# A change to a kernel

A Trainium2 kernel in raw Bass. Each change is traced through the code before it is run; then its result is given, and at the end why.

## The kernel

This version passes the check below. Parts that the changes do not touch are left out, as marked.

~~~python
from contextlib import ExitStack
import concourse.bass as bass
from concourse import mybir
P = 128
ALU = mybir.AluOpType
ACT = mybir.ActivationFunctionType
AX = mybir.AxisListType
F32 = mybir.dt.float32
F32R = mybir.dt.float32r
BF16 = mybir.dt.bfloat16
I32 = mybir.dt.int32
U32 = mybir.dt.uint32
MAGIC = 12582912.0
def moe_ffn(nc, x, xT, condT, rms, wg, wgb, gg, ggb, w, b1, b2, b3, fwT, fbias, out):
    T, H = x.shape
    E = wg.shape[1]
    M = b1.shape[1]
    NB = condT.shape[1]
    G = condT.shape[0]
    C = T // P
    HK, MK = H // P, M // P
    WE = HK * M + MK * M + MK * H
    W2O, W3O = HK * M, HK * M + MK * M
    NT = (2 * T + E * (P - 1)) // P
    DUMMY = 2 * T
    CW = C * E
    SB = T // NB
    assert C * 2 == NB and SB * 2 == P and HK == 2 and MK == 4
    with ExitStack() as ctx:
        def sb(name, shape, dt=F32):
            return ctx.enter_context(nc.sbuf_tensor(name, shape, dt))
        def sem(name):
            return ctx.enter_context(nc.semaphore(name))
        pair_rows = nc.dram_tensor("pair_rows", [2 * T + 2 * P, H], F32, kind="Internal").ap()
        CH = 512
        EC = WE // CH
        RING = 3
        SLOT = 2 * WE
# ... lines 39 to 41 left out
        slots = [nc.alloc_sbuf_tensor_at(f"slot{n}", [P, SLOT], F32, offset=ring_at + n * SLOT * 4)
                 for n in range(RING)]
        def slot_words(n, words):
            return slots[n][:, 0:words]
# ... lines 46 to 56 stand in the diff
        CG = 4
        NG = C // CG
        scratch = stage[:, WE:WE + 4 * CG * H]
        q16 = [scratch[:, n * CG * H // 2:(n + 1) * CG * H // 2].bitcast(BF16) for n in range(2)]
        qT = [scratch[:, (n + 2) * CG * H // 2:(n + 3) * CG * H // 2].bitcast(BF16) for n in range(2)]
        res = [scratch[:, (n + 2) * CG * H:(n + 3) * CG * H] for n in range(2)]
        taken = [0]
        def tmp(words):
            taken[0] += words
            assert taken[0] <= scratch.shape[1]
            return scratch[:, taken[0] - words:taken[0]]
        take_now = [sb(f"take_now{n}", [P, 1], I32) for n in range(2)]
        put_now = [sb(f"put_now{n}", [P, 1], I32) for n in range(2)]
        rows = [sb(f"rows{n}", [P, H]) for n in range(2)]
        xt = [sb(f"xt_{n}", [P, H], F32R) for n in ("rounded", "rest")]
        h1 = sb("h1", [P, M])
        h2 = sb("h2", [P, M])
        h1T = [[sb(f"h1T{b}_{n}", [P, M], F32R) for n in ("rounded", "rest")] for b in range(2)]
        h2T = [[sb(f"h2T{b}_{n}", [P, M], F32R) for n in ("rounded", "rest")] for b in range(2)]
        small = sb("small", [P, 21 * C])
        gate_in = sb("gate_in", [P, 2 * P])
        y = [sb(f"y{n}", [P, H]) for n in range(2)]
        b1_b = sb("b1_b", [P, E * M])
        b2_b = sb("b2_b", [P, E * M])
        b3_b = sb("b3_b", [P, E * H])
        ident = sb("ident", [P, P])
        ident16 = sb("ident16", [P, P], BF16)
        ones16 = rows[0][:, 0:P // 2].bitcast(BF16)
        ones32 = sb("ones32", [P, P])
        earlier = rows[1][:, 0:P // 2].bitcast(BF16)
# ... lines 87 to 95 stand in the diff
        rms_sb = y[0][:, 0:HK]
        wg_sb = gate_in[:, 0:HK * E].rearrange("p (k e) -> p k e", k=HK)
        wgf = gate_in[:, HK * E:2 * HK * E].rearrange("p (k e) -> p k e", k=HK)
        condT_sb = gate_in[0:G, P:P + NB]
        gg_sb = y[0][0:G, 1 * E:2 * E]
        wgb_sb = y[0][0:NB, 2 * E:3 * E]
        ggb_sb = y[0][0:NB, 3 * E:4 * E]
        gb = y[0][0:NB, 4 * E:5 * E]
        gb_col = sb("gb_col", [NB, CW])
        sumsq = small[:, 12 * C:13 * C]
        mean_sq = small[:, 13 * C:14 * C]
        root = small[:, 14 * C:15 * C]
        rs = small[:, 15 * C:16 * C]
        tmp_c = small[:, 16 * C:17 * C]
        zero = sb("zero", [P, 1])
        prob = tmp(CW)
        rest = tmp(CW)
        t8 = tmp(CW)
        is_first = tmp(CW)
        is_second = tmp(CW)
        chosen16 = tmp(CW // 2).bitcast(BF16)
        top = small[:, 17 * C:18 * C]
        first = small[:, 18 * C:19 * C]
        second = small[:, 19 * C:20 * C]
        which = sb("which", [P, 2, C])
        pair_w = sb("pair_w", [P, 2, C])
# ... lines 122 to 136 stand in the diff
        tile_e = sb("tile_e", [P, NT], I32)
        tile_start = tmp(NT)
        pace = tmp(NT)
        pace_i = sb("pace_i", [P, NT + 1], I32)
        experts_i = sb("experts_i", [P, NT + 1], I32)
        low_done_f = sb("low_done_f", [P, 1])
        low_done_i = sb("low_done_i", [P, 1], I32)
        low_done = sb("low_done", [P, 1], I32)
        tab = tmp(2 * NT)
        tab_k = tmp(NT)
        tab_v = tmp(NT)
        tab_x = tmp(NT)
        take_row = sb("take_row", [P, NT], I32)
        put_row = sb("put_row", [P, NT], I32)
        fw_sb = h1
        fw_pos = h2
        fw_q = sb("fw_q", [P, HK, H], BF16)
        fb_b = sb("fb_b", [P, H])
        fsum = sb("fsum", [P, 1])
# ... lines 156 to 161 left out
        i_inv = sb("i_inv", [P, 1])
        out_scale = sb("out_scale", [P, 1])
        magic = sb("magic", [P, 1])
        bank = [ctx.enter_context(nc.psum_tensor(f"bank{n}", [P, 512], F32)) for n in range(8)]
        p_l1, p_l2, p_l3, p_t0, p_t1, p_t2 = bank[:6]
        p_rank, p_total, p_table = bank[0], bank[1], bank[2]
        p_gate, p_small = bank[6], bank[7]
        p_qT = [bank[0], bank[1]]
        p_out = [[bank[2], bank[3]], [bank[4], bank[5]]]
        small_in = sem("small_in")
        ffn_in = sem("ffn_in")
        bias_in = sem("bias_in")
# ... lines 174 to 186 stand in the diff
        gates_done = sem("gates_done")
        sumsq_done = sem("sumsq_done")
        mean_ready = sem("mean_ready")
        root_ready = sem("root_ready")
        logits_ready = sem("logits_ready")
# ... lines 192 to 198 stand in the diff
        fsum_ready = sem("fsum_ready")
        fsum_done = sem("fsum_done")
        dma_go = sem("dma_go")
        take_set = sem("take_set")
        put_set = sem("put_set")
        gathered = [sem(f"gathered{n}") for n in range(2)]
# ... lines 205 to 210 left out
        low_in = [sem(f"low_in{n}") for n in range(4)]
        high_in = [sem(f"high_in{n}") for n in range(4)]
        res_in = sem("res_in")
        low_scaled = sem("low_scaled")
# ... lines 215 to 220 stand in the diff
        PEEL, TURNS = 4, NT + 2
        STEADY = (NT - 3 - PEEL) // 2 * 2
        def turns(eng, body):
            for i in range(PEEL):
                body(0, i)
            with eng.Fori(0, STEADY // 2) as pair:
                body(pair, PEEL)
                body(pair, PEEL + 1)
            for i in range(PEEL + STEADY, TURNS):
                body(0, i)
        def is_tile(pair, n):
            return not isinstance(pair, int) or 0 <= n < NT
        def later(pair, n, first):
            return not isinstance(pair, int) or n >= first
# ... lines 235 to 243 stand in the diff
            return ap[:, n * QC * H:(n + 1) * QC * H].rearrange("p (c h) -> p c h", c=QC)
        def token_rows(dram, first_row, n):
# ... lines 246 to 251 stand in the diff
                             ).then_inc(feat_in[n], 16)
                sp.dma_start(quarter(x_tok, n), token_rows(x, 0, n)).then_inc(tok_in[n], 16)
            def raw(e):
                sp.dma_start(stage[:, e % 2 * WE:(e % 2 + 1) * WE], w[:, e, :]).then_inc(w_in[e], 16)
            def came(e):
                sp.wait_ge(w_in[e], 16)
# ... lines 258 to 267 stand in the diff
                raw(e)
            came(E - 2)
            came(E - 1)
            low_rows = sp.value_load(low_done[0:1, 0:1], min_val=0, max_val=16 * NT)
            sp.wait_ge(scattered[0], low_rows)
            sp.wait_ge(scattered[1], low_rows)
            for n in range(4):
                sp.dma_start(quarter(y_low, n), token_rows(pair_rows, 0, n)).then_inc(low_in[n], 16)
            sp.dma_start(x_res.rearrange("p (c h) -> p c h", c=C), x.rearrange("(c p) h -> p c h", p=P)).then_inc(res_in, 16)
            sp.wait_ge(scattered[0], 16 * ((NT + 1) // 2))
            sp.wait_ge(scattered[1], 16 * (NT // 2))
            for n in range(4):
                sp.dma_start(quarter(y_high, n), token_rows(pair_rows, T, n)).then_inc(high_in[n], 16)
            out_v = out.rearrange("(g c p) h -> p g c h", p=P, c=CG)
            with sp.Fori(0, NG // 2) as turn:
                for n in range(2):
                    sp.wait_ge(res_ready, 2 * turn + n + 1)
                    sp.dma_start(out_v[:, bass.ds(2 * turn + n, 1), :, :].rearrange("p g c h -> p (g c) h"),
                                 res[n][:, :].rearrange("p (c h) -> p c h", c=CG)).then_inc(stored[n], 16)
            for n in range(2):
                sp.wait_ge(stored[n], 16 * (NG // 2))
        @block.gpsimd
        def _(pool):
            steps = [0]
            def step(ins):
                steps[0] += 1
                ins.then_inc(pool_step, 1)
                pool.wait_ge(pool_step, steps[0])
            for dst, value in ((ident, 0.0), (ident16, 0.0), (earlier, 1.0), (batch_half, 0.0), (batch_col, 0.0),
                               (ones16, 1.0), (ones32, 1.0)):
                step(nc.gpsimd.memset(dst[:, :], value))
            for m in (ident, ident16):
                step(nc.gpsimd.affine_select(out=m[:, :], in_=m[:, :], compare_op=ALU.not_equal, fill=1.0, base=0,
                                             pattern=[[-1, P]], channel_multiplier=1))
            step(nc.gpsimd.affine_select(out=earlier[:, :], in_=earlier[:, :], compare_op=ALU.is_gt, fill=0.0, base=0,
# ... lines 303 to 305 left out
            for h in range(2):
                step(nc.gpsimd.affine_select(out=batch_col[:, :], in_=batch_col[:, :], compare_op=ALU.not_equal,
                                             fill=1.0, base=-h * C, pattern=[[-1, C]], channel_multiplier=1))
            def count(out_ap, pattern, base=0, mult=0):
                return nc.gpsimd.iota(out_ap, pattern=pattern, base=base, channel_multiplier=mult,
# ... lines 311 to 320 stand in the diff
            pool.sem_inc(consts_ready, 1)
            def round_expert(e):
                nc.gpsimd.dma_start(
                    ring[:, bass.ds(e % RING * SLOT, SLOT)].rearrange("p (c s w) -> p c s w", c=EC, s=2)[:, :, 0, :],
                    w[:, bass.ds(e, 1), :].rearrange("p e (c w) -> p (e c) w", w=CH)).then_inc(rounded_in, 16)
            def split(chunk):
# ... lines 327 to 337 stand in the diff
                if later(pair, n, 2):
                    pool.wait_ge(t0_done, i - 1)
                nc.gpsimd.tensor_copy(take_now[b][:, :], take_row[:, bass.ds(i, 1)]).then_inc(take_set, 1)
                pool.wait_ge(take_set, i + 1)
                pool.sem_inc(dma_go, 1)
                nc.gpsimd.indirect_dma_start(
                    rows[b][:, :], None, x, bass.IndirectOffsetOnAxis(ap=take_now[b][:, 0:1].bitcast(U32), axis=0)
                ).then_inc(gathered[b], 16)
            def scatter(pair, n):
# ... lines 347 to 349 left out
                nc.gpsimd.tensor_copy(put_now[b][:, :], put_row[:, bass.ds(i, 1)]).then_inc(put_set, 1)
                pool.wait_ge(put_set, i + 1)
                pool.wait_ge(y_ready, i + 1)
                pool.sem_inc(dma_go, 1)
                nc.gpsimd.indirect_dma_start(
                    pair_rows, bass.IndirectOffsetOnAxis(ap=put_now[b][:, 0:1].bitcast(U32), axis=0), y[b][:, :], None
# ... lines 356 to 367 left out
            def round_next(pair, n):
                before = pool.value_load(experts_i[0:1, bass.ds(2 * pair + n, 1)], min_val=1, max_val=E)
                after = pool.value_load(experts_i[0:1, bass.ds(2 * pair + n + 1, 1)], min_val=1, max_val=E)
                with pool.If(before < after):
                    round_expert(pool.value_load(experts_i[0:1, bass.ds(2 * pair + n, 1)], min_val=1, max_val=E - 1))
# ... lines 373 to 381 left out
            pool.wait_ge(res_in, 16)
            pool.wait_ge(ffn_in, 32)
            xr = x_res.rearrange("p (c h) -> p c h", c=C)
            for n in range(4):
# ... lines 386 to 416 stand in the diff
                    act.wait_ge(t2_done, i - 1)
                    if later(pair, n, 4):
                        act.wait_ge(l3_done, i - 3)
                    nc.scalar.activation(h2T[b][0][:, :], p_t2[:, :], ACT.Relu).then_inc(h2T_rounded, 1)
                if is_tile(pair, n + 1):
                    act.wait_ge(t0_done, i + 2)
                    nc.scalar.activation(xt[0][:, :], p_t0[:, 0:H], ACT.Copy).then_inc(xt_rounded, 1)
# ... lines 424 to 429 left out
            nc.scalar.activation(xt[0][:, :], p_t0[:, 0:H], ACT.Copy).then_inc(xt_rounded, 1)
            turns(act, turn)
            for n in range(4):
                act.wait_ge(low_in[n], 16)
                for c in range(n * QC, (n + 1) * QC):
# ... lines 435 to 451 stand in the diff
            steps = [0]
            V = nc.vector
            def step(ins):
                steps[0] += 1
                ins.then_inc(vec_step, 1)
                dve.wait_ge(vec_step, steps[0])
            def by_ce(ap):
                return ap.rearrange("p (c e) -> p c e", e=E)
            def over_e(ap):
                return ap.unsqueeze(2).to_broadcast([P, C, E])
            e_of = count_e[:, :].unsqueeze(1).to_broadcast([P, C, E])
            step(V.memset(magic[:, :], -MAGIC))
# ... lines 464 to 466 left out
            dve.wait_ge(small_in, 16 * 6)
# ... lines 468 to 471 left out
            dve.wait_ge(consts_ready, 1)
            step(V.tensor_tensor(gb[:, :], p_small[0:NB, 0:E], wgb_sb[:, :], ALU.add))
            step(V.tensor_tensor(gb[:, :], gb[:, :], ggb_sb[:, :], ALU.add))
            V.tensor_tensor(gb_col[:, :].rearrange("p (c e) -> p c e", e=E),
                            gb[:, :].unsqueeze(1).to_broadcast([NB, C, E]),
                            batch_col[:, :].unsqueeze(2).to_broadcast([NB, C, E]), ALU.mult).then_inc(gb_ready, 1)
            dve.wait_ge(ffn_in, 32)
            V.tensor_reduce(fsum[:, :], fw_sb[:, :], AX.X, ALU.add, apply_absolute_value=True).then_inc(fsum_ready, 1)
            dve.wait_ge(fsum_done, 1)
            step(V.tensor_scalar(w_scale[:, :], p_small[:, 16:17], 1.0 / (H * H), None, ALU.mult))
            step(V.tensor_scalar(thr[:, 0:1], w_scale[:, :], 0.5, None, ALU.mult))
            step(V.tensor_scalar(thr[:, 1:2], w_scale[:, :], -0.5, None, ALU.mult))
            step(V.tensor_scalar(fw_pos[:, :], fw_sb[:, :], thr[:, 0:1], None, ALU.is_gt))
            step(V.scalar_tensor_tensor(fw_pos[:, :], fw_sb[:, :], thr[:, 1:2], fw_pos[:, :], ALU.is_lt, ALU.subtract))
            step(V.tensor_scalar(fw_q[:, :, :].rearrange("p k o -> p (k o)"), fw_pos[:, :], -1.0, None, ALU.mult))
            dve.wait_ge(sumsq_done, 1)
            V.tensor_scalar(mean_sq[:, :], sumsq[:, :], 1.0 / H, 1e-6, ALU.mult, ALU.add).then_inc(mean_ready, 1)
            dve.wait_ge(root_ready, 1)
            step(V.reciprocal(rs[:, :], root[:, :]))
            step(V.tensor_tensor(tmp_c[:, :], rs[:, :], rs[:, :], ALU.mult))
            step(V.tensor_tensor(tmp_c[:, :], tmp_c[:, :], mean_sq[:, :], ALU.mult))
# ... lines 493 to 516 stand in the diff
            step(V.tensor_tensor(by_ce(is_first[:, :]), e_of, over_e(which[:, 0, :]), ALU.is_equal))
            step(V.tensor_tensor(by_ce(is_second[:, :]), e_of, over_e(which[:, 1, :]), ALU.is_equal))
# ... lines 519 to 535 stand in the diff
            step(V.tensor_tensor(tot[:, :], incl[:, :], tot[:, :], ALU.subtract))
            step(V.tensor_tensor(by_ce(slot_at[:, :]), by_ce(p_rank[:, 0:CW]),
                                 tot[:, :].rearrange("p (e c) -> p c e", e=E), ALU.add))
            step(V.scalar_tensor_tensor(by_ce(slot_at[:, :]), n_tiles[:, :].unsqueeze(1).to_broadcast([P, C, E]),
# ... lines 540 to 559 stand in the diff
            step(V.tensor_reduce(tab_x[:, :], past[:, :].rearrange("p (t e) -> p t e", t=NT), AX.X, ALU.add))
            step(V.tensor_copy(tile_e[:, :], tab_x[:, :]))
            step(V.tensor_tensor(past[:, :].rearrange("p (t e) -> p t e", t=NT), past[:, :].rearrange("p (t e) -> p t e", t=NT),
                                 tile_end[:, 0:E - 1].unsqueeze(1).to_broadcast([P, NT, E - 1]), ALU.mult))
            step(V.tensor_reduce(tile_start[:, :], past[:, :].rearrange("p (t e) -> p t e", t=NT), AX.X, ALU.max))
            step(V.tensor_tensor(pace[:, :], count_t[:, :], tile_start[:, :], ALU.subtract))
            step(V.tensor_scalar(pace[:, :], pace[:, :], 1.5, float(EC), ALU.mult, ALU.min))
            step(V.memset(experts_i[:, 0:1], 1))
            step(V.tensor_scalar(experts_i[:, 1:NT + 1], tab_x[:, :], 2.0, float(E), ALU.add, ALU.min))
            step(V.tensor_scalar(tab_x[:, :], tab_x[:, :], float(EC), float(EC), ALU.mult, ALU.add))
            step(V.tensor_tensor(pace[:, :], pace[:, :], tab_x[:, :], ALU.add))
            step(V.tensor_tensor(pace[:, 0:NT - 1], pace[:, 0:NT - 1], tab_x[:, 1:NT], ALU.max))
            step(V.memset(pace_i[:, 0:1], EC))
            step(V.tensor_scalar(pace_i[:, 1:NT + 1], pace[:, :], float(EC * E), None, ALU.min))
            step(V.tensor_scalar(low_done_f[:, :], n_tiles[:, E - 1:E], 8.0, 8.0, ALU.mult, ALU.add))
            step(V.tensor_copy(low_done_i[:, :], low_done_f[:, :]))
            step(V.tensor_scalar(low_done[:, :], low_done_i[:, :], -16, None, ALU.bitwise_and))
# ... lines 577 to 579 left out
            step(V.scalar_tensor_tensor(tab_x[:, :], a, float(P), b_, ALU.mult, ALU.add))
            step(V.tensor_scalar(tab_k[:, :], a, C + 0.5, None, ALU.is_gt))
            step(V.scalar_tensor_tensor(tab_k[:, :], tab_k[:, :], -float(T), tab_x[:, :], ALU.mult, ALU.add))
            step(V.tensor_scalar(take_row[:, :], tab_k[:, :], -float(P), 0.0, ALU.add, ALU.max))
            step(V.tensor_scalar(tab_v[:, :], a, 0.5, None, ALU.is_lt))
# ... lines 585 to 590 stand in the diff
                return dve.value_load(tile_e[0:1, bass.ds(2 * pair + n, 1)], min_val=0, max_val=E - 1)
            def rest_of(dst, psum, ready, relu):
                if relu:
                    V.scalar_tensor_tensor(dst[1][:, :], psum, 0.0, dst[0][:, :].bitcast(F32),
                                           ALU.max, ALU.subtract).then_inc(ready, 1)
                else:
                    V.tensor_tensor(dst[1][:, :], psum, dst[0][:, :].bitcast(F32), ALU.subtract).then_inc(ready, 1)
            def turn(pair, n):
                i, b = 2 * pair + n, n % 2
                if is_tile(pair, n):
# ... lines 601 to 604 left out
                    V.tensor_tensor(h1[:, :], p_l1[:, :], b1_b[:, bass.ds(e * M, M)],
                                    ALU.add).then_inc(h1_ready, 1)
# ... lines 607 to 612 left out
                if is_tile(pair, n - 1):
# ... lines 614 to 617 left out
                    V.tensor_tensor(h2[:, :], p_l2[:, :], b2_b[:, bass.ds(e * M, M)],
                                    ALU.add).then_inc(h2_ready, 1)
# ... lines 620 to 622 left out
                if is_tile(pair, n - 2):
# ... lines 624 to 627 left out
                    V.tensor_tensor(y[b][:, :], p_l3[:, 0:H], b3_b[:, bass.ds(e * H, H)],
                                    ALU.add).then_inc(y_ready, 1)
            dve.wait_ge(xt_rounded, 1)
            rest_of(xt, p_t0[:, 0:H], xt_ready, False)
            turns(dve, turn)
            for n in range(4):
                dve.wait_ge(high_in[n], 16)
                dve.wait_ge(low_scaled, n + 1)
                for c in range(n * QC, (n + 1) * QC):
                    part = y_high[:, c * H:(c + 1) * H]
                    last = V.scalar_tensor_tensor(part, part, pair_w[:, 1, c:c + 1], y_low[:, c * H:(c + 1) * H],
                                                  ALU.mult, ALU.add)
                step(last)
                step(V.tensor_reduce(amax[:, n:n + 1], y_high[:, n * QC * H:(n + 1) * QC * H], AX.X, ALU.max,
                                     apply_absolute_value=True))
            V.tensor_reduce(amax1[:, :], amax[:, :], AX.X, ALU.max).then_inc(amax_ready, 1)
            dve.wait_ge(amax_T, 1)
            V.tensor_reduce(amax_row[:, :], p_small[0:1, 0:P], AX.X, ALU.max).then_inc(amax_one, 1)
            dve.wait_ge(amax_all, 1)
# ... lines 647 to 688 stand in the diff
                for c in range(n * QC, (n + 1) * QC):
                    for k in range(HK):
                        PE.matmul(p_gate[:, c * E:(c + 1) * E], x_feat[:, k, c * P:(c + 1) * P], wgf[:, k, :],
# ... lines 692 to 706 stand in the diff
            last.then_inc(tables_done, 1)
            pe.wait_ge(routed, 1)
            def expert(pair, n):
                return pe.value_load(tile_e[0:1, bass.ds(2 * pair + n, 1)], min_val=0, max_val=E - 1)
            def product(psum, lhs, chunks, width, e, first, done):
                slot_at = e % RING * SLOT
                for k in range(chunks):
                    at = 2 * CH * (first + k * width // CH) + k * width % CH
                    rounded = ring[:, bass.ds(slot_at + at, width)]
                    rest = ring[:, bass.ds(slot_at + (at + CH), width)]
                    part = [t[:, k * P:(k + 1) * P] for t in lhs]
                    PE.matmul(psum[:, 0:width], part[1], rounded, start=(k == 0), stop=False)
                    PE.matmul(psum[:, 0:width], part[0], rest, start=False, stop=False)
                    last = PE.matmul(psum[:, 0:width], part[0], rounded, start=False, stop=(k == chunks - 1))
                last.then_inc(done, 1)
            def transposes(psum, src, chunks, done):
# ... lines 723 to 725 left out
            def transpose_rows(pair, n):
                pe.wait_ge(gathered[n % 2], 16 * (pair + n // 2 + 1))
# ... lines 728 to 730 left out
            def turn(pair, n):
# ... lines 732 to 757 left out
                if is_tile(pair, n - 2):
# ... lines 759 to 762 left out
                    product(p_l3, h2T[b], MK, H, e3, W3O // CH, l3_done)
            transpose_rows(0, 0)
            turns(pe, turn)
            pe.wait_ge(amax_ready, 1)
# ... lines 767 to 773 stand in the diff
                    pe.wait_ge(qT_ready, g - 1)
                pq = p_qT[b][:, :].bitcast(BF16)
# ... lines 776 to 781 stand in the diff
                for c in range(CG):
                    for k in range(HK):
                        j = c * HK + k
                        last = PE.matmul(p_out[b][c // 2][:, (c % 2) * H:(c % 2 + 1) * H],
# ... lines 786 to 791 stand in the diff
    import numpy as np
    import concourse.bacc as bacc
    from concourse.bass_utils import run_bass_kernel_spmd
# ... lines 795 to 797 left out
    E = np_(L0_cond_W1).shape[0]
# ... lines 799 to 801 left out
    arrays = {
        "x": x_rows,
        "xT": x_rows.T,
        "condT": np_(cond_256).reshape(-1, 2, np_(cond_256).shape[-1]).transpose(2, 1, 0).reshape(np_(cond_256).shape[-1], -1),
        "rms": np_(L0_cond_rms_w).reshape(-1, 128).T,
        "wg": np_(L0_cond_wg_W), "wgb": np_(L0_cond_wg_b), "gg": np_(L0_cond_gg_W), "ggb": np_(L0_cond_gg_b),
# ... lines 808 to 819 left out
~~~

## The check

Each version is built for the chip and then run in the instruction-level simulator with its race detector on. The run must end, and the outputs must be finite and agree with the reference within bounds. A version can fail by a data race, a semaphore race, a deadlock, NaN or inf, wrong values, a read of memory that it has not written, or a refusal by the build. The simulator fills memory that was never written with NaN and refuses most reads of bytes that still belong to an earlier tile.

## Change 1, to the kernel above

~~~diff
--- before.py
+++ after.py
@@ -46,11 +46,13 @@
         x_tok = slot_words(1, C * H)
         x_feat = slot_words(2, HK * T).rearrange("p (k t) -> p k t", k=HK)
         half = C * P // 2
-        onehot_r, onehot_t = [], []
+        onehot_r, onehot_t, is_in_tile = [], [], []
         for k in range(2):
             onehot_r.append(slots[1 + k][:, 0:half].bitcast(BF16).rearrange("p (c r) -> p c r", c=C))
             onehot_t.append(slots[1 + k][:, half:half + C * NT].bitcast(BF16)
                             .rearrange("p (c v t) -> p c v t", c=C, v=2))
+            is_in_tile.append(slots[1 + k][:, half + C * NT:half + C * NT + C * NT // 2].bitcast(BF16)
+                              .rearrange("p (c t) -> p c t", c=C))
         y_low = slot_words((E - 2) % RING, C * H)
         x_res = slot_words((E - 3) % RING, C * H)
         y_high = slot_words((E - 1) % RING, C * H)
@@ -87,9 +89,8 @@
         count_r = tmp(P)
         count_t = tmp(NT)
         count_e = y[1][:, 3 * E:4 * E]
-        col_no = y[1][:, P:P + C]
+        col_no = y[1][:, P:P + 2 * C]
         part_no = sb("part_no", [P, 1])
-        full_at = small[:, 20 * C:21 * C]
         dummy_no = tmp(NT)
         batch_half = rows[0][0:NB, P:2 * P]
         batch_col = gate_in[0:NB, P // 2:P // 2 + C]
@@ -122,15 +123,11 @@
         tot = tmp(CW)
         seg = tmp(CW)
         incl = tmp(CW)
-        n_over = tmp(E * C)
         n_tiles = y[1][:, 0 * E:1 * E]
         tile_end = y[1][:, 1 * E:2 * E]
         one_e = y[1][:, 2 * E:3 * E]
         slot_at = tmp(CW)
         slot = small[:, 0 * C:2 * C].rearrange("p (k c) -> p k c", k=2)
-        slot_i = small[:, 6 * C:8 * C].bitcast(I32).rearrange("p (k c) -> p k c", k=2)
-        slot_hi = small[:, 8 * C:10 * C].bitcast(I32).rearrange("p (k c) -> p k c", k=2)
-        slot_lo = small[:, 10 * C:12 * C].bitcast(I32).rearrange("p (k c) -> p k c", k=2)
         slot_t = small[:, 2 * C:4 * C].rearrange("p (k c) -> p k c", k=2)
         slot_r = small[:, 4 * C:6 * C].rearrange("p (k c) -> p k c", k=2)
         past = tmp(NT * (E - 1))
@@ -174,13 +171,16 @@
         feat_in = [sem(f"feat_in{n}") for n in range(4)]
         tok_in = [sem(f"tok_in{n}") for n in range(4)]
         w_in = [sem(f"w_in{n}") for n in range(E)]
+        weights_ready = sem("weights_ready")
+        slots_ready = sem("slots_ready")
+        low_tiles, high_tiles = sem("low_tiles"), sem("high_tiles")
+        rows_ready = sem("rows_ready")
         raw_ready = sem("raw_ready")
         rounded_in = sem("rounded_in")
         chunks_done = sem("chunks_done")
         pool_step = sem("pool_step")
         consts_ready = sem("consts_ready")
         vec_step = sem("vec_step")
-        quant_step = sem("quant_step")
         wgf_ready = sem("wgf_ready")
         cond_done = sem("cond_done")
         gb_ready = sem("gb_ready")
@@ -192,7 +192,6 @@
         exp_done = sem("exp_done")
         chosen_ready = sem("chosen_ready")
         ranks_done = sem("ranks_done")
-        onehots_ready = sem("onehots_ready")
         onehots_p = sem("onehots_p")
         tables_done = sem("tables_done")
         routed = sem("routed")
@@ -215,6 +214,7 @@
         res_biased = sem("res_biased")
         amax_ready, amax_T, amax_one, amax_all, scales_ready = (
             sem("amax_ready"), sem("amax_T"), sem("amax_one"), sem("amax_all"), sem("scales_ready"))
+        clipped = sem("clipped")
         rounded, q_ready, qT_done, qT_ready, ffn_done, res_ready = (
             sem("rounded"), sem("q_ready"), sem("qT_done"), sem("qT_ready"), sem("ffn_done"), sem("res_ready"))
         stored = [sem(f"stored{n}") for n in range(2)]
@@ -235,9 +235,13 @@
         def groups(eng, body):
             body(0, 0)
             body(0, 1)
-            with eng.Fori(0, NG // 2 - 1) as pair:
+            with eng.Fori(0, NG // 2 - 2) as pair:
                 body(pair, 2)
                 body(pair, 3)
+            body(0, NG - 2)
+            body(0, NG - 1)
+        def is_group(pair, n):
+            return not isinstance(pair, int) or n < NG
         block = ctx.enter_context(nc.Block())
         QC = C // 4
         def quarter(ap, n):
@@ -246,6 +250,10 @@
             return dram[first_row + n * QC * P:first_row + (n + 1) * QC * P, :].rearrange("(c p) h -> p c h", p=P)
         @block.sync
         def _(sp):
+            for dst, src in ((rms_sb[:, :], rms), (wg_sb[:, :, :], wg.rearrange("(k p) e -> p k e", p=P)),
+                             (condT_sb[:, :], condT), (gg_sb[:, :], gg), (wgb_sb[:, :], wgb.partition_broadcast(NB)),
+                             (ggb_sb[:, :], ggb.partition_broadcast(NB))):
+                sp.dma_start(dst, src).then_inc(small_in, 16)
             for n in range(4):
                 sp.dma_start(x_feat[:, :, n * QC * P:(n + 1) * QC * P],
                              xT[:, n * QC * P:(n + 1) * QC * P].rearrange("(k p) t -> p k t", p=P)
@@ -258,10 +266,11 @@
                 sp.sem_inc(raw_ready, 1)
             raw(0)
             came(0)
-            sp.wait_ge(routed, 1)
-            raw(1)
             sp.wait_ge(chunks_done, EC)
             raw(2)
+            sp.wait_ge(weights_ready, 1)
+            sp.wait_ge(gathered[1], 16)
+            raw(1)
             for e in range(3, E):
                 came(e - 2)
                 sp.wait_ge(chunks_done, EC * (e - 1))
@@ -311,10 +320,9 @@
                                       allow_small_or_imprecise_dtypes=True)
             step(count(count_r[:, :], [[1, P]]))
             step(count(count_t[:, :], [[1, NT]]))
-            step(count(count_e[:, :], [[1, E]]))
-            step(count(col_no[:, :], [[1, C]], base=1))
+            step(count(count_e[:, :], [[1, E]], base=-E))
+            step(count(col_no[:, :], [[1, 2 * C]], base=1))
             step(count(part_no[:, :], [[0, 1]], mult=1))
-            step(count(full_at[:, :], [[P, C]]))
             step(count(dummy_no[:, 0:NT - 1].rearrange("p (a b) -> p a b", b=2), [[0, NT // 2], [P, 2]],
                        base=DUMMY + P, mult=1))
             step(count(dummy_no[:, NT - 1:NT], [[0, 1]], base=DUMMY + P, mult=1))
@@ -327,11 +335,20 @@
                 at = chunk % (RING * EC) * (2 * CH)
                 nc.gpsimd.tensor_tensor(ring[:, bass.ds(at + CH, CH)], stage[:, bass.ds(chunk % (2 * EC) * CH, CH)],
                                         ring[:, bass.ds(at, CH)].bitcast(F32), ALU.subtract).then_inc(chunks_done, 1)
+            pool.wait_ge(feat_in[3], 16)
             round_expert(0)
             pool.wait_ge(rounded_in, 16)
             pool.wait_ge(raw_ready, 1)
             for chunk in range(EC):
                 split(chunk)
+            pool.wait_ge(slots_ready, 1)
+            nc.gpsimd.tensor_tensor(is_in_tile[1], slot_t[:, 1, :].unsqueeze(2).to_broadcast([P, C, NT]),
+                                    count_t[:, :].unsqueeze(1).to_broadcast([P, C, NT]), ALU.is_equal
+                                    ).then_inc(high_tiles, 1)
+            pool.wait_ge(high_tiles, 1)
+            nc.gpsimd.tensor_tensor(onehot_t[1][:, :, 0, :], is_in_tile[1],
+                                    col_no[:, C:2 * C].unsqueeze(2).to_broadcast([P, C, NT]), ALU.mult
+                                    ).then_inc(high_tiles, 1)
             pool.wait_ge(routed, 1)
             def gather(pair, n):
                 i, b = 2 * pair + n, n % 2
@@ -386,31 +403,34 @@
                 part = xr[:, n * QC:(n + 1) * QC, :]
                 nc.gpsimd.tensor_tensor(part, part, fb_b[:, :].unsqueeze(1).to_broadcast([P, QC, H]),
                                         ALU.add).then_inc(res_biased, 1)
+            def clip(pair, n):
+                g = 2 * pair + n
+                pool.wait_ge(rounded, g + 1)
+                part = y_high[:, bass.ds(g * CG * H, CG * H)]
+                nc.gpsimd.tensor_scalar(part, part, MAGIC - 128.0, MAGIC + 127.0, ALU.max, ALU.min
+                                        ).then_inc(clipped, 1)
+            groups(pool, clip)
         @block.scalar
         def _(act):
-            for dst, src in ((rms_sb[:, :], rms), (wg_sb[:, :, :], wg.rearrange("(k p) e -> p k e", p=P)),
-                             (condT_sb[:, :], condT), (gg_sb[:, :], gg), (wgb_sb[:, :], wgb.partition_broadcast(NB)),
-                             (ggb_sb[:, :], ggb.partition_broadcast(NB))):
-                act.dma_start(dst, src).then_inc(small_in, 16)
             act.dma_start(fw_sb[:, :].rearrange("p (k o) -> p k o", k=HK),
                           fwT.rearrange("(k p) o -> p k o", p=P)).then_inc(ffn_in, 16)
             act.dma_start(fb_b[:, :], fbias.partition_broadcast(P)).then_inc(ffn_in, 16)
-            for dst, src in ((b1_b, b1), (b2_b, b2), (b3_b, b3)):
-                act.dma_start(dst[:, :], src.rearrange("e m -> (e m)").partition_broadcast(P)).then_inc(bias_in, 16)
             for n in range(4):
                 act.wait_ge(tok_in[n], 16)
                 for c in range(n * QC, (n + 1) * QC):
                     part = x_tok[:, c * H:(c + 1) * H]
                     last = nc.scalar.activation(part, part, ACT.Square, accum_out=sumsq[:, c:c + 1])
             last.then_inc(sumsq_done, 1)
+            for dst, src in ((b1_b, b1), (b2_b, b2), (b3_b, b3)):
+                act.dma_start(dst[:, :], src.rearrange("e m -> (e m)").partition_broadcast(P)).then_inc(bias_in, 16)
             act.wait_ge(mean_ready, 1)
             nc.scalar.activation(root[:, :], mean_sq[:, :], ACT.Sqrt).then_inc(root_ready, 1)
+            for k, tiles in enumerate((low_tiles, high_tiles)):
+                act.wait_ge(tiles, 1)
+                nc.scalar.activation(onehot_t[k][:, :, 1, :], is_in_tile[k], ACT.Copy,
+                                     scale=part_no[:, 0:1]).then_inc(onehots_p, 1)
             act.wait_ge(logits_ready, 1)
-            nc.scalar.activation(prob[:, :], rest[:, :], ACT.Exp).then_inc(exp_done, 1)
-            for k in range(2):
-                act.wait_ge(onehots_ready, k + 1)
-                nc.scalar.activation(onehot_t[k][:, :, 1, :], onehot_t[k][:, :, 1, :], ACT.Copy,
-                                     scale=part_no[:, 0:1]).then_inc(onehots_p, 1)
+            nc.scalar.activation(prob[:, :], prob[:, :], ACT.Exp).then_inc(exp_done, 1)
             def turn(pair, n):
                 i, b = 2 * pair + n, n % 2
                 if is_tile(pair, n - 2):
@@ -435,17 +455,22 @@
                     part = y_low[:, c * H:(c + 1) * H]
                     last = nc.scalar.activation(part, part, ACT.Copy, scale=pair_w[:, 0, c:c + 1])
                 last.then_inc(low_scaled, 1)
-            def group(pair, n):
+            def integers(pair, n):
                 g, b = 2 * pair + n, n % 2
-                act.wait_ge(rounded, g + 1)
+                act.wait_ge(clipped, g + 1)
                 if later(pair, n, 2):
                     act.wait_ge(qT_done, g - 1)
                 nc.scalar.activation(q16[b][:, :], y_high[:, bass.ds(g * CG * H, CG * H)], ACT.Identity,
                                      bias=magic[:, 0:1]).then_inc(q_ready, 1)
+            def group(pair, n):
+                g, b = 2 * pair + n, n % 2
+                if is_group(pair, n + 1):
+                    integers(pair, n + 1)
                 act.wait_ge(qT_done, g + 1)
                 if later(pair, n, 2):
                     act.wait_ge(ffn_done, g - 1)
                 nc.scalar.activation(qT[b][:, :], p_qT[b][:, :].bitcast(BF16), ACT.Copy).then_inc(qT_ready, 1)
+            integers(0, 0)
             groups(act, group)
         @block.vector
         def _(dve):
@@ -493,24 +518,17 @@
             step(V.tensor_scalar(tmp_c[:, :], tmp_c[:, :], -0.5, 1.5, ALU.mult, ALU.add))
             step(V.tensor_tensor(rs[:, :], rs[:, :], tmp_c[:, :], ALU.mult))
             dve.wait_ge(gates_done, 1)
-            step(V.tensor_tensor(by_ce(rest[:, :]), by_ce(p_gate[:, 0:CW]), over_e(rs[:, :]), ALU.mult))
-            step(V.tensor_tensor(rest[:, :], rest[:, :], p_gate[:, CW:2 * CW], ALU.add))
-            step(V.tensor_reduce(top[:, :], by_ce(rest[:, :]), AX.X, ALU.max))
-            V.tensor_tensor(by_ce(rest[:, :]), by_ce(rest[:, :]), over_e(top[:, :]), ALU.subtract).then_inc(logits_ready, 1)
-            dve.wait_ge(exp_done, 1)
-            step(V.tensor_reduce(top[:, :], by_ce(prob[:, :]), AX.X, ALU.add))
-            step(V.reciprocal(top[:, :], top[:, :]))
-            step(V.tensor_tensor(by_ce(prob[:, :]), by_ce(prob[:, :]), over_e(top[:, :]), ALU.mult))
-            def largest(values, number, onehot):
-                step(V.tensor_reduce(top[:, :], by_ce(values[:, :]), AX.X, ALU.max))
-                step(V.tensor_tensor(by_ce(t8[:, :]), by_ce(values[:, :]), over_e(top[:, :]), ALU.is_equal))
-                step(V.scalar_tensor_tensor(by_ce(t8[:, :]), by_ce(t8[:, :]), -float(E), e_of, ALU.mult, ALU.add))
+            step(V.tensor_tensor(by_ce(prob[:, :]), by_ce(p_gate[:, 0:CW]), over_e(rs[:, :]), ALU.mult))
+            step(V.tensor_tensor(prob[:, :], prob[:, :], p_gate[:, CW:2 * CW], ALU.add))
+            def largest(values, peak, number, onehot):
+                step(V.tensor_reduce(peak[:, :], by_ce(values[:, :]), AX.X, ALU.max))
+                step(V.tensor_tensor(by_ce(t8[:, :]), by_ce(values[:, :]), over_e(peak[:, :]), ALU.is_equal))
+                step(V.tensor_tensor(by_ce(t8[:, :]), by_ce(t8[:, :]), e_of, ALU.mult))
                 step(V.tensor_reduce(number[:, :], by_ce(t8[:, :]), AX.X, ALU.min))
-                step(V.tensor_scalar(number[:, :], number[:, :], float(E), None, ALU.add))
                 step(V.tensor_tensor(by_ce(onehot[:, :]), e_of, over_e(number[:, :]), ALU.is_equal))
-            largest(prob, first, is_first)
-            step(V.scalar_tensor_tensor(rest[:, :], is_first[:, :], -2.0, prob[:, :], ALU.mult, ALU.add))
-            largest(rest, second, is_second)
+            largest(prob, top, first, is_first)
+            step(V.scalar_tensor_tensor(rest[:, :], is_first[:, :], -3e38, prob[:, :], ALU.mult, ALU.add))
+            largest(rest, tmp_c, second, is_second)
             V.tensor_tensor(chosen16[:, :], is_first[:, :], is_second[:, :], ALU.add).then_inc(chosen_ready, 1)
             step(V.tensor_tensor(which[:, 0, :], first[:, :], second[:, :], ALU.min))
             step(V.tensor_tensor(which[:, 1, :], first[:, :], second[:, :], ALU.max))
@@ -519,17 +537,13 @@
             def pick(dst, onehot, values):
                 step(V.tensor_tensor(t8[:, :], onehot[:, :], values[:, :], ALU.mult))
                 step(V.tensor_reduce(dst, by_ce(t8[:, :]), AX.X, ALU.add))
-            pick(pair_w[:, 0, :], is_first, prob)
-            pick(pair_w[:, 1, :], is_second, prob)
             dve.wait_ge(ranks_done, 1)
             step(V.tensor_copy(tot[:, :].rearrange("p (e c) -> p e c", e=E),
                                p_total[:, 0:CW].rearrange("p (c e) -> p e c", e=E)))
             step(V.tensor_tensor_scan(incl[:, :], seg[:, :], tot[:, :], 0.0, ALU.mult, ALU.add))
             in_expert = incl[:, :].rearrange("p (e c) -> p e c", e=E)
-            step(V.tensor_tensor(n_over[:, :].rearrange("p (e c) -> p e c", e=E),
-                                 in_expert[:, :, C - 1:C].to_broadcast([P, E, C]),
-                                 full_at[:, :].unsqueeze(1).to_broadcast([P, E, C]), ALU.is_gt))
-            step(V.tensor_reduce(n_tiles[:, :], n_over[:, :].rearrange("p (e c) -> p e c", e=E), AX.X, ALU.add))
+            step(V.tensor_scalar(n_tiles[:, :].unsqueeze(2), in_expert[:, :, C - 1:C], 1.0 / P, 0.5 - 0.5 / P, ALU.mult, ALU.add))
+            step(V.tensor_scalar(n_tiles[:, :], n_tiles[:, :], MAGIC, MAGIC, ALU.add, ALU.subtract))
             step(V.tensor_scalar(n_tiles[:, :], n_tiles[:, :], 1.0, None, ALU.max))
             step(V.tensor_tensor_scan(tile_end[:, :], one_e[:, :], n_tiles[:, :], 0.0, ALU.mult, ALU.add))
             step(V.tensor_tensor(n_tiles[:, :], tile_end[:, :], n_tiles[:, :], ALU.subtract))
@@ -540,20 +554,22 @@
                                         float(P), by_ce(slot_at[:, :]), ALU.mult, ALU.add))
             pick(slot[:, 0, :], is_first, slot_at)
             pick(slot[:, 1, :], is_second, slot_at)
-            step(V.tensor_copy(slot_i[:, :, :], slot[:, :, :]))
-            step(V.tensor_scalar(slot_hi[:, :, :], slot_i[:, :, :], 7, None, ALU.arith_shift_right))
-            step(V.tensor_scalar(slot_lo[:, :, :], slot_i[:, :, :], P - 1, None, ALU.bitwise_and))
-            step(V.tensor_copy(slot_t[:, :, :], slot_hi[:, :, :]))
-            step(V.tensor_copy(slot_r[:, :, :], slot_lo[:, :, :]))
+            step(V.tensor_scalar(slot_t[:, :, :], slot[:, :, :], 1.0 / P, 0.5 / P - 0.5, ALU.mult, ALU.add))
+            step(V.tensor_scalar(slot_t[:, :, :], slot_t[:, :, :], MAGIC, MAGIC, ALU.add, ALU.subtract))
+            V.scalar_tensor_tensor(slot_r[:, :, :], slot_t[:, :, :], -float(P), slot[:, :, :], ALU.mult, ALU.add
+                                   ).then_inc(slots_ready, 1)
+            dve.wait_ge(slots_ready, 1)
+            V.tensor_tensor(is_in_tile[0], slot_t[:, 0, :].unsqueeze(2).to_broadcast([P, C, NT]),
+                            count_t[:, :].unsqueeze(1).to_broadcast([P, C, NT]), ALU.is_equal).then_inc(low_tiles, 1)
+            dve.wait_ge(low_tiles, 1)
+            V.tensor_tensor(onehot_t[0][:, :, 0, :], is_in_tile[0],
+                            col_no[:, 0:C].unsqueeze(2).to_broadcast([P, C, NT]), ALU.mult).then_inc(low_tiles, 1)
             for k in range(2):
-                step(V.tensor_tensor(onehot_t[k][:, :, 1, :], slot_t[:, k, :].unsqueeze(2).to_broadcast([P, C, NT]),
-                                     count_t[:, :].unsqueeze(1).to_broadcast([P, C, NT]), ALU.is_equal))
-                step(V.tensor_tensor(onehot_t[k][:, :, 0, :], onehot_t[k][:, :, 1, :],
-                                     col_no[:, :].unsqueeze(2).to_broadcast([P, C, NT]), ALU.mult))
-                V.tensor_tensor(onehot_r[k][:, :, :], slot_r[:, k, :].unsqueeze(2).to_broadcast([P, C, P]),
-                                count_r[:, :].unsqueeze(1).to_broadcast([P, C, P]), ALU.is_equal).then_inc(onehots_ready, 1)
-                if k == 0:
-                    step(V.tensor_scalar(col_no[:, :], col_no[:, :], float(C), None, ALU.add))
+                for c in range(0, C, C // 2):
+                    V.tensor_tensor(onehot_r[k][:, c:c + C // 2, :],
+                                    slot_r[:, k, c:c + C // 2].unsqueeze(2).to_broadcast([P, C // 2, P]),
+                                    count_r[:, :].unsqueeze(1).to_broadcast([P, C // 2, P]), ALU.is_equal
+                                    ).then_inc(rows_ready, 1)
             step(V.tensor_tensor(past[:, :].rearrange("p (t e) -> p t e", t=NT),
                                  count_t[:, :].unsqueeze(2).to_broadcast([P, NT, E - 1]),
                                  tile_end[:, 0:E - 1].unsqueeze(1).to_broadcast([P, NT, E - 1]), ALU.is_ge))
@@ -585,6 +601,14 @@
             step(V.tensor_tensor(tab_v[:, :], tab_v[:, :], dummy_no[:, :], ALU.mult))
             step(V.tensor_tensor(tab_x[:, :], tab_x[:, :], tab_v[:, :], ALU.add))
             V.tensor_scalar(put_row[:, :], tab_x[:, :], -float(P), None, ALU.add).then_inc(routed, 1)
+            V.tensor_tensor(by_ce(prob[:, :]), by_ce(prob[:, :]), over_e(top[:, :]), ALU.subtract).then_inc(logits_ready, 1)
+            dve.wait_ge(exp_done, 1)
+            step(V.tensor_reduce(top[:, :], by_ce(prob[:, :]), AX.X, ALU.add))
+            step(V.reciprocal(top[:, :], top[:, :]))
+            step(V.tensor_tensor(by_ce(prob[:, :]), by_ce(prob[:, :]), over_e(top[:, :]), ALU.mult))
+            pick(pair_w[:, 0, :], is_first, prob)
+            pick(pair_w[:, 1, :], is_second, prob)
+            dve.sem_inc(weights_ready, 1)
             dve.wait_ge(routed, 1)
             dve.wait_ge(bias_in, 48)
             def expert(pair, n):
@@ -647,42 +671,33 @@
             step(V.tensor_scalar(i_scale[:, :], p_small[:, 0:1], 1.0 / 127.0, None, ALU.mult))
             step(V.reciprocal(i_inv[:, :], i_scale[:, :]))
             step(V.tensor_tensor(out_scale[:, :], w_scale[:, :], i_scale[:, :], ALU.mult))
-            def quantize(pair, n):
-                g = 2 * pair + n
-                part = y_high[:, bass.ds(g * CG * H, CG * H)]
-                step_q(V.tensor_scalar(part, part, i_inv[:, 0:1], MAGIC, ALU.mult, ALU.add), 2 * pair + n + 1)
-                V.tensor_scalar(part, part, MAGIC - 128.0, MAGIC + 127.0, ALU.max, ALU.min).then_inc(rounded, 1)
-            def step_q(ins, n):
-                ins.then_inc(quant_step, 1)
-                dve.wait_ge(quant_step, n)
-            def finish(pair, n):
-                g = 2 * pair + n
+            def scale(pair, n):
+                part = y_high[:, bass.ds((2 * pair + n) * CG * H, CG * H)]
+                V.tensor_scalar(part, part, i_inv[:, 0:1], MAGIC, ALU.mult, ALU.add).then_inc(rounded, 1)
+            def group(pair, n):
+                g, b = 2 * pair + n, n % 2
+                if is_group(pair, n + 2):
+                    scale(pair, n + 2)
                 dve.wait_ge(ffn_done, g + 1)
                 if later(pair, n, 2):
-                    dve.wait_ge(stored[n % 2], 16 * (pair + n // 2))
+                    dve.wait_ge(stored[b], 16 * (pair + n // 2))
                 for h in range(2):
                     last = V.scalar_tensor_tensor(
-                        res[n % 2][:, h * 2 * H:(h + 1) * 2 * H], p_out[n % 2][h][:, :], out_scale[:, 0:1],
+                        res[b][:, h * 2 * H:(h + 1) * 2 * H], p_out[b][h][:, :], out_scale[:, 0:1],
                         x_res[:, bass.ds(g * CG * H + h * 2 * H, 2 * H)], ALU.mult, ALU.add)
                 last.then_inc(res_ready, 1)
-            quantize(0, 0)
-            quantize(0, 1)
+            scale(0, 0)
+            scale(0, 1)
             dve.wait_ge(res_biased, 4)
-            finish(0, 0)
-            quantize(0, 2)
-            finish(0, 1)
-            quantize(0, 3)
-            with dve.Fori(0, NG // 2 - 2) as pair:
-                for n in (2, 3):
-                    finish(pair, n)
-                    quantize(pair, n + 2)
-            for n in range(NG - 2, NG):
-                finish(0, n)
+            groups(dve, group)
         @block.tensor
         def _(pe):
             PE = nc.tensor
             pe.wait_ge(small_in, 16 * 6)
+            pe.wait_ge(consts_ready, 1)
             PE.matmul(p_small[0:NB, 0:E], condT_sb[:, :], gg_sb[:, :], start=True, stop=True).then_inc(cond_done, 1)
+            pe.wait_ge(fsum_ready, 1)
+            PE.matmul(p_small[:, 16:17], ones32[:, :], fsum[:, :], start=True, stop=True).then_inc(fsum_done, 1)
             pe.wait_ge(wgf_ready, 1)
             for n in range(4):
                 pe.wait_ge(feat_in[n], 16)
@@ -692,15 +707,15 @@
                                   start=(k == 0), stop=(k == HK - 1))
             pe.wait_ge(gb_ready, 1)
             PE.matmul(p_gate[:, CW:2 * CW], batch_half[:, :], gb_col[:, :], start=True, stop=True).then_inc(gates_done, 1)
-            pe.wait_ge(fsum_ready, 1)
-            PE.matmul(p_small[:, 16:17], ones32[:, :], fsum[:, :], start=True, stop=True).then_inc(fsum_done, 1)
             pe.wait_ge(chosen_ready, 1)
             PE.matmul(p_rank[:, 0:CW], earlier[:, :], chosen16[:, :], start=True, stop=True)
             PE.matmul(p_total[:, 0:CW], ones16[:, :], chosen16[:, :], start=True, stop=True).then_inc(ranks_done, 1)
             for k in range(2):
-                pe.wait_ge(onehots_ready, k + 1)
+                pe.wait_ge((low_tiles, high_tiles)[k], 2)
                 pe.wait_ge(onehots_p, k + 1)
                 for c in range(C):
+                    if c % (C // 2) == 0:
+                        pe.wait_ge(rows_ready, 2 * k + 2 * c // C + 1)
                     last = PE.matmul(p_table[:, 0:2 * NT], onehot_r[k][:, c, :],
                                      onehot_t[k][:, c, :, :].rearrange("p v t -> p (v t)"),
                                      start=(k == 0 and c == 0), stop=(k == 1 and c == C - 1))
@@ -767,7 +782,7 @@
             PE.transpose(p_small[0:1, 0:P], amax1[:, :], ident[:, :]).then_inc(amax_T, 1)
             pe.wait_ge(amax_one, 1)
             PE.matmul(p_small[:, 0:1], ones32[0:1, :], amax_row[:, :], start=True, stop=True).then_inc(amax_all, 1)
-            def group(pair, n):
+            def transpose_group(pair, n):
                 g, b = 2 * pair + n, n % 2
                 pe.wait_ge(q_ready, g + 1)
                 if later(pair, n, 2):
@@ -776,6 +791,10 @@
                 for j in range(CG * HK):
                     last = PE.transpose(pq[:, j * P:(j + 1) * P], q16[b][:, j * P:(j + 1) * P], ident16[:, :])
                 last.then_inc(qT_done, 1)
+            def group(pair, n):
+                g, b = 2 * pair + n, n % 2
+                if is_group(pair, n + 1):
+                    transpose_group(pair, n + 1)
                 pe.wait_ge(qT_ready, g + 1)
                 if later(pair, n, 2):
                     pe.wait_ge(res_ready, g - 1)
@@ -786,6 +805,7 @@
                                          qT[b][:, j * P:(j + 1) * P], fw_q[:, k, :],
                                          start=(k == 0), stop=(k == HK - 1))
                 last.then_inc(ffn_done, 1)
+            transpose_group(0, 0)
             groups(pe, group)
 def kernel(x, cond_256, L0_cond_rms_w, L0_cond_wg_W, L0_cond_wg_b, L0_cond_gg_W, L0_cond_gg_b, L0_cond_W1,
            L0_cond_b1, L0_cond_W2, L0_cond_b2, L0_cond_W3, L0_cond_b3, L0_ffn_weight, L0_ffn_bias):
~~~

### Trace

1. The diff, in order.
- `is_in_tile[k]` is added in slots 1 and 2, after `onehot_t[k]`.
- `col_no` widens to 2C; `full_at`, `n_over`, `slot_i`, `slot_hi` and `slot_lo` go.
- Semaphores: `weights_ready`, `slots_ready`, `low_tiles`, `high_tiles`, `rows_ready` and `clipped` are added; `quant_step` and `onehots_ready` go.
- `groups` peels the last two groups; `is_group` is new.
- The `small_in` loads move from act to sp. On sp, `raw(2)` precedes `raw(1)`, which now waits on `weights_ready` and `gathered[1]`.
- Pool: `count_e` base -E, a wait on `feat_in[3]`, high tile one-hots, and `clip`.
- Act: bias loads later, part-number scaling before Exp, `integers` one group ahead.
- Vector: top-2 on logits, softmax after `routed`, tile arithmetic through MAGIC, `scale` two groups ahead.
- PE: the fsum matmul earlier, split waits for the tables, transposes one group ahead.

2. Sizes. HK=2 and MK=4 give H=256, M=512, WE=1024+2048+1024=4096, SLOT=8192 words. The dimensions are not printed. T=4096, E=8 would be consistent: C=32, NB=64, CW=256, NG=8, NT=(8192+1016)//128=71. Then `half`=2048, C*NT=2272, and `is_in_tile` ends at 4320+1136=5456, inside 8192. `col_no` takes y[1] words 128..191, clear of `count_e` (24..31). NB must fit 128 partitions, so C≤64 and 128+2C≤256 always. Scratch use falls.

3. Does the tile count survive? `1.0 / P, 0.5 - 0.5 / P` gives, for n=128k, k+0.496, which rounds to k. For n=128k+1 it gives k+0.5039, which rounds to k+1. n=0 gives 0, then max 1. MAGIC=1.5*2^23 has spacing 1, and the Vector engine computes in fp32. That equals the old count of 128c below n. For slot 128t+r, `1.0 / P, 0.5 / P - 0.5` gives t-0.496 at r=0 and t+0.496 at r=127; both round to t. `slot_r` is slot-128t, exact. High columns become C+1..2C, the old `col_no` plus C.

4. Does top-2 survive? `e_of` is now e-E. `t8*e_of` is e-E at the maximum and zero elsewhere, so the min is the lowest tied index minus E. `is_first` compares `e_of` with it, and `which` stays in the same numbering. The mask `-3e38` is finite in fp32; times 0 it adds nothing. The second call writes `tmp_c`, whose last use was the rs refinement, so `top` still holds the first maximum when `prob - top` is formed. Softmax preserves order, so the choices match. Exp inputs are ≤0 and the sum is at least about 1: no inf.

5. One-hots on three engines. Vector steps `slot_t`, and `slot_r` increments `slots_ready` to 1. Pool waits for it and writes `is_in_tile[1]` in slot 2. Can PE still be reading `x_feat` there? Vector passed `gates_done` first, incremented by the last gate matmul. Slot 1 held `x_tok`; Act squared it before `sumsq_done`, which Vector also waited for. Pool increments `high_tiles` on `is_in_tile[1]`, waits 1, then writes v=0 and reaches 2. The Trainium skill warns that consecutive Pool instructions are no barrier between cores; the wait is present. Act waits 1 and writes v=1 from `is_in_tile[k]`. Those bytes interleave with v=0 in runs of 2*NT bytes but never coincide. PE waits for 2 and for `onehots_p` k+1, incremented by Act alone. `rows_ready` is asked for 1, 2 at c=0, C/2, then 3, 4; Vector increments it four times in that order. Each semaphore has one incrementing engine.

6. PE start. It waits `small_in` 96, `consts_ready`, does cond, then `fsum_ready`. Could this form a cycle? Vector needs cond, `consts_ready` and `ffn_in` before fsum, none of which needs the gate matmuls. `wgf_ready` is incremented in an unprinted place; the printed waits need nothing later from PE. Bank 7: both reads of `p_small[0:NB, 0:E]` end in steps before `fsum_ready`, so the matmul at column 16 meets no reader.

7. Softmax after `routed`. `prob`, `is_first`, `is_second` and `t8` lie in scratch, which is stage half 1, and `raw(1)` overwrites it. Sp waits `weights_ready`, incremented after the last stepped `pick`. Is the unstepped `routed` instruction, which reads `tab_x` in scratch, also covered? Sp waits `gathered[1]` 16, whose DMA Pool issues after `wait_ge(routed, 1)`. Act's Exp is covered by `exp_done`. The scratch readers of `count_t` and `count_r` on Pool and Vector finish before PE's `tables_done`. Vector's wait on it is in left-out lines, though the `p_table` results cannot be used otherwise. Act reads `pair_w` at the end, after `low_in` loads that sp issued after `weights_ready`.

8. Can sp's new wait deadlock? `gather(0, 1)` waits no PE count, since `later(pair, n, 2)` is false. It must precede Pool's first wait on the second `raw_ready`; that order is in left-out lines. PE needs tile 1's rows early in any case, and no printed line shows a cycle. `raw(2)` uses half 0, freed by `chunks_done` EC. At e=3, `came(1)`, then `chunks_done` 2*EC, then `raw(3)` into half 1: consistent. Ring slot 1 is refilled only past `routed`, after the one-hots are read.

9. Last phase, NG=8. The `Fori` runs 2 trips: groups 2..5, then 6 and 7. Vector's scale covers 0, 1, then 2..7: group 5 scales 7, and 6 and 7 scale none. Pool clips g after `rounded` g+1; the part is in place and disjoint from scales in flight. Pool adds the bias to `x_res` before clipping, so Vector's `res_biased` 4 is met. Clipping after MAGIC rounding uses the same bounds as before.

10. Pipeline by hand. Act does integers 0, 1, waits `qT_done` 1, writes qT 0, then integers 2 (`clipped` 3, `qT_done` 1). PE transposes 0, 1, waits `qT_ready` 1, does ffn 0, then transposes 2 (`q_ready` 3, `qT_ready` 1). Vector group 0 scales 2 before waiting `ffn_done` 1, so `clipped` 3 does not depend on later work. Middle, g=4: transpose 5 waits `q_ready` 6 and `qT_ready` 4, so bank 1 has been read for g=3. At g=7 no lookahead runs; `stored` is asked for 16*3, supplied by stores of groups 1, 3, 5. q16[b] is rewritten only past `qT_done` g-1. PE writes bank b while Act reads the other bank; `p_out` waits `res_ready` g-1. No collision.

11. Legality. Pool's added operands are all SBUF: slots, `count_t`, `col_no`, `y_high`. Vector operands from PSUM are one per instruction. The new [P,E,1] output matches `in_expert[:, :, C-1:C]`. Every new name has a writer ahead of its first reader.

12. Nothing fails in the printed lines. The riskiest access is `raw(1)` over scratch; `sp.wait_ge(weights_ready, 1)` with `sp.wait_ge(gathered[1], 16)` closes it. The residue is the unprinted Pool order in step 8. The forecast is a pass.

Verdict before the run: it passes the check (chance of passing: 84 in 100).

### Result

The version was refused by the build.

~~~text
AssertionError: tensor_tensor on nc.gpsimd: is_equal with in0 dt.float32, in1 dt.float32 and out dt.bfloat16 has no Pool-engine datapath: with a floating-point out the Pool engine runs only pow, or add, subtract and mult on floating-point inputs (neuron-cc: NCC_IBIR766 "the Pool engine only supports pow/add/subtract/mult for float TensorTensor", or NCC_IXCG966 / NCC_IXCG083 when in0 is a 32- or 64-bit integer); use nc.vector.tensor_tensor
  line 837, in kernel: moe_ffn(nc, out=out, **args)
  line 298, in moe_ffn: @block.gpsimd
  line 345, in _: nc.gpsimd.tensor_tensor(is_in_tile[1], slot_t[:, 1, :].unsqueeze(2).to_broadcast([P, C, NT]),
~~~

## Trying a fix

The build refuses the Pool instruction that writes `is_in_tile[1]`. Its inputs `slot_t` and `count_t` are float32, its output is bfloat16 and its operation is `ALU.is_equal`. The message allows a Pool `tensor_tensor` with floating-point output only pow, add, subtract and mult. Change 1 set this off by moving the high comparison from Vector to Pool. Step 11 checked the memory of Pool's operands and not the operation.

A repair can let Vector form the comparison after `slots_ready` and still count one on `high_tiles` for Act and Pool. Pool's following multiplication by `col_no` is permitted and can stay, so the high column product remains off Vector. The other printed Pool `tensor_tensor` instructions use subtract, add or mult. `clip` is a `tensor_scalar`, which this message does not name.

~~~diff
--- before.py
+++ after.py
@@ -342,8 +342,4 @@
             for chunk in range(EC):
                 split(chunk)
-            pool.wait_ge(slots_ready, 1)
-            nc.gpsimd.tensor_tensor(is_in_tile[1], slot_t[:, 1, :].unsqueeze(2).to_broadcast([P, C, NT]),
-                                    count_t[:, :].unsqueeze(1).to_broadcast([P, C, NT]), ALU.is_equal
-                                    ).then_inc(high_tiles, 1)
             pool.wait_ge(high_tiles, 1)
             nc.gpsimd.tensor_tensor(onehot_t[1][:, :, 0, :], is_in_tile[1],
@@ -562,4 +558,6 @@
             V.tensor_tensor(is_in_tile[0], slot_t[:, 0, :].unsqueeze(2).to_broadcast([P, C, NT]),
                             count_t[:, :].unsqueeze(1).to_broadcast([P, C, NT]), ALU.is_equal).then_inc(low_tiles, 1)
+            V.tensor_tensor(is_in_tile[1], slot_t[:, 1, :].unsqueeze(2).to_broadcast([P, C, NT]),
+                            count_t[:, :].unsqueeze(1).to_broadcast([P, C, NT]), ALU.is_equal).then_inc(high_tiles, 1)
             dve.wait_ge(low_tiles, 1)
             V.tensor_tensor(onehot_t[0][:, :, 0, :], is_in_tile[0],
~~~

Vector can run the comparison, and its increment takes `high_tiles` to 1. Pool waits for that before its multiplication takes the count to 2. Two engines now increment one semaphore, but Pool's increment is ordered after Vector's, so Act's wait for 1 does not race, and PE still needs 2. Vector's earlier `gates_done` wait covers slot 2. The main risk is another fault hidden by the refusal, such as Pool's `clip` or left-out ordering. Chance of passing: 77 in 100.

The patched version passed the check.

The run confirms that the refusal is gone and that the patched version passes; it was not run on a chip. The patch cures the fault for the check. It gives up the high comparison on Pool, which Vector now issues ahead of the low product, and keeps the high product on Pool. Two engines now increment `high_tiles`, Pool's increment ordered after Vector's. The run tested both hunks only together.

## Why change 1 failed

The deciding rule comes from the message: Pool's `tensor_tensor` takes a limited set of operations for a floating-point output, and a comparison is not in it. No semaphore or timing matters, since the assertion is raised while the instruction is being built. Before the change, the tile comparisons ran as `V.tensor_tensor(..., ALU.is_equal)`, and the Pool `tensor_tensor` calls printed were the subtraction in `split` and the addition on `x_res`.

On a chip. The build refuses this version, so no program exists and nothing reaches a chip.

The trace in hindsight. Step 11 failed. It closed legality with "Pool's added operands are all SBUF", which leaves the operation and its dtypes unchecked. Step 5 walked through the very line, "Pool waits for it and writes `is_in_tile[1]`", and tested only its ordering. A comparison legal on Vector was taken to be legal on Pool, although none of the Pool `tensor_tensor` calls printed in the passing kernel is a comparison.

Step 12's "Nothing fails in the printed lines" was false for the same reason, since the refused line is printed. Step 6 speaks of both reads of `p_small[0:NB, 0:E]`, but only one is printed; its conclusion does not depend on the count. Step 7's claim that the scratch readers of `count_t` finish before `tables_done` was false: Vector reads `count_t` again for `past` and `pace` after the one-hots, and no wait of PE on the way to `tables_done` counts those reads. They are stepped ahead of `weights_ready`, which covers them before `raw(1)`. Step 8's open question about Pool order did not decide the result, and the patched version passed with that order unchanged.

To carry over. When a change moves a `tensor_tensor` from Vector to Pool, check the ALU operation together with its input and output dtypes: with floating-point inputs and output Pool accepts only `pow`, `add`, `subtract` and `mult`, so `is_equal` on float32 with a bfloat16 output is refused.
